# A change to a kernel

A Trainium2 kernel in raw Bass. Each change is traced through the code before it is run; then its result is given, and at the end why.

## The inputs

From the reference program:

~~~python
kernel_name = 'mk_macaron_d1_jaxref_r2_a7ff87'
~~~

The reference program's inputs, by name, type and shape:

~~~text
L0_attn_x: float32 [1, 4096, 1024]
L0_attn_W_in: float32 [2048, 1024]
L0_attn_conv_w: float32 [1024, 4]
L0_attn_conv_b: float32 [1024]
L0_attn_W_xproj: float32 [96, 1024]
L0_attn_W_dt: float32 [1024, 64]
L0_attn_b_dt: float32 [1024]
L0_attn_A_log: float32 [1024, 16]
L0_attn_Dskip: float32 [1024]
L0_attn_W_out: float32 [1024, 1024]
L0_ffn_weight: float32 [1024, 1024]
L0_ffn_bias: float32 [1024]
~~~

## The kernel

This version passes the check below. Parts that the changes do not touch are left out, as marked.

~~~python
from contextlib import ExitStack
import concourse.bass as bass
from concourse import mybir
ALU = mybir.AluOpType
ACT = mybir.ActivationFunctionType
AX_X = mybir.AxisListType.X
F32 = mybir.dt.float32
F16 = mybir.dt.float16
I32 = mybir.dt.int32
RADD = bass.bass_isa.ReduceOp.add
RABSMAX = bass.bass_isa.ReduceOp.absmax
P = 128
L, D = 4096, 1024
NS = 16
R = 64
G = D // P
HALF = 512
# ... lines 18 to 20 left out
T2 = 256
C2 = L // T2
TT2 = T2 // P
# ... lines 24 to 31 left out
def wait(eng, sem, count):
    if isinstance(count, int) and count <= 0:
        return
    eng.wait_ge(sem, count)
def wait_alone(eng, sem, count):
    if not isinstance(count, int):
        eng.wait_ge(sem, 1)
    wait(eng, sem, count)
def row_stats(dve, nc, row, stats, mv, vn, idle, chain, ready, read, k):
    for h in range(2):
        ins = nc.vector.bn_stats(stats[:, 6 * h:6 * h + 6], row[:, h * HALF:(h + 1) * HALF])
# ... lines 43 to 56 left out
def first_pass(nc, sem, ins, tern, wu_all, consts, ident, split_dram, dram):
    with ExitStack() as ctx:
        def sb(name, shape, dt=F32):
            return ctx.enter_context(nc.sbuf_tensor(name, shape, dt))
# ... lines 61 to 69 left out
        x1 = [sb(f"x1_{i}", [P, D]) for i in range(2)]
        xn = [sb(f"xn{i}", [P, D]) for i in range(2)]
        xt = sb("xt", [P, 2, G, P], F16)
        xz = [sb(f"xz{i}", [P, 2, 2, G, T2], F16) for i in range(2)]
# ... lines 74 to 85 left out
        dtu = [late2[:, (2 + i) * T1:(3 + i) * T1] for i in range(2)]
# ... lines 87 to 100 left out
        minus_half = consts["minus_half"]
        def bank(name, shape=(P, HALF)):
# ... lines 103 to 141 left out
        def last(k):
            return isinstance(k, int) and k + 1 >= L // P
# ... lines 144 to 153 left out
        def turned(k, f_on):
            if isinstance(k, int):
                return 0 < k <= L // P
            return f_on
        def had_u(i, j):
            before = i if j else i - 1
            return not isinstance(i, int) or 0 <= before < C1
        ITEMS, PER_STEP = 24, 3
        def w_items(i, j):
            if not isinstance(i, int) or i > 0:
# ... lines 164 to 180 left out
        with nc.Block() as block:
            @block.sync
            def _(sp):
# ... lines 184 to 189 left out
                def load_x(k, b, row):
                    wait_alone(sp, xn_done[0], k - 1)
                    wait_alone(sp, xb_done, k - 1)
                    sp.dma_start(xin[b][:], ins["x"][bass.ds(row, P), :]).then_inc(x_loaded[b], 16)
# ... lines 194 to 216 left out
                def s_stores(d, j, phase):
                    for v, kind, g in s_units(j, phase, "xcy") + s_units_before(j, phase):
                        if kind == "x":
                            wait_alone(sp, s_free[v % 2], d * NU + v // 2 + 1)
                            sp.dma_start(dram["b"][bass.ds(d * 2, 2)].rearrange("h n t -> n h t"),
                                         xdbl[R:R + NS, :].rearrange("n (h t) -> n h t", h=2)).then_inc(b_stored, 16)
                        if kind == "c":
                            wait_alone(sp, s_free[v % 2], d * NU + v // 2 + 1)
                            with nc.allow_non_contiguous_dma(reason="64 bytes a token"):
                                sp.dma_start(dram["ct"][bass.ds(d * T1, T1), :].rearrange("(t p) n -> p t n", p=P),
                                             ct[:]).then_inc(ct_stored, 16)
                        if kind == "y" and g % 2:
                            wait_alone(sp, s_free[v % 2], d * NU + v // 2 + 1)
                            sp.dma_start(dram["y0"][bass.ds(d * T1, T1), (g - 1) * P:(g + 1) * P].rearrange(
                                "(t p) n -> p t n", p=P), y0[g // 2 % 2]).then_inc(y0_stored[g // 2 % 2], 16)
                        if kind == "d":
                            wait_alone(sp, dt_done, d * G + g + 1)
                            wait_alone(sp, dtu_done, d * G + g + 1)
                            for name, tile in (("dt", dt), ("dtu", dtu)):
                                sp.dma_start(dram[name][bass.ds(d * 2, 2), :, g].rearrange("h p t -> p h t"),
                                             tile[g % 2][:].rearrange("p (h t) -> p h t", h=2)
                                             ).then_inc(dt_stored[g % 2], 16)
                def step(i, par, j, f_on, u_on, s_on):
# ... lines 240 to 247 left out
                    if j == 0 and turned(k, f_on):
                        for b in range(2):
                            wait_alone(sp, tr_split[1][b], k)
                        for a in range(2):
                            sp.dma_start(dram["xz"][bass.ds(i * 2, 2), a].rearrange("h p n -> p h n"),
                                         xz[par][:, a].rearrange("p h k t -> p h (k t)")).then_inc(xz_stored[par], 16)
                    if k == 2:
                        sp.wait_ge(const_done, 1)
                        sp.dma_start(dram["hb"], half_bias[:]).then_inc(hb_stored, 16)
                    if f_on:
                        wait_alone(sp, x1_done, k * 2 + 2)
                        sp.dma_start(dram["x1"][bass.ds(k * P, P), :], x1[j % 2][:]).then_inc(x1_stored[j % 2], 16)
# ... lines 260 to 275 left out
            def _(pool):
# ... lines 277 to 288 left out
                def s_work(d, dpar, j, phase):
                    for v, kind, g in s_units_before(j, phase):
# ... lines 291 to 293 left out
                        nc.gpsimd.tensor_tensor(dtu[g % 2], dt[g % 2][:], u[dpar][:, g, :], ALU.mult).then_inc(dtu_done, 1)
                def step(i, par, j, f_on, u_on, s_on):
                    k = (i + 1) * TT1 + j
                    if f_on:
# ... lines 298 to 300 left out
                        if isinstance(k, int) and k == 0:
                            pool.wait_ge(const_done, 1)
                        nc.gpsimd.tensor_tensor(x1[j % 2][:], xin[j % 2][:], half_bias[:], ALU.add).then_inc(xb_done, 1)
# ... lines 304 to 317 left out
            def _(act):
# ... lines 319 to 326 left out
                def u_work(i, g):
# ... lines 328 to 330 left out
                    nc.scalar.activation(up[g % 2][:, 3:3 + T1], p_u[g % 2][:], ACT.Copy,
                                         scale=consts["u_scale"]).then_inc(up_done, 1)
# ... lines 333 to 340 left out
                def s_work(d, j, phase):
                    for v, kind, g in s_units(j, phase, "xd"):
# ... lines 343 to 348 left out
                        if kind == "d":
# ... lines 350 to 352 left out
                            if isinstance(d, int) and d == 0:
# ... lines 354 to 360 left out
                            nc.scalar.activation(ex[g % 2], ex[g % 2], ACT.Exp, scale=-1.0).then_inc(exp_done, 1)
# ... lines 362 to 384 left out
                def step(i, par, j, f_on, u_on, s_on):
# ... lines 386 to 403 left out
                    if f_on:
                        normalise(1, x1[j % 2][:], k)
# ... lines 406 to 421 left out
            def _(dve):
# ... lines 423 to 443 left out
                def s_work(d, dpar, j, phase):
                    for v, kind, g in s_units(j, phase, "cy") + s_units_before(j, phase):
# ... lines 446 to 451 left out
                        if kind == "y":
                            wait(dve, s_full[v % 2], d * NU + v // 2 + 1)
                            wait(dve, y0_stored[g // 2 % 2], (d * 2 + g // 4) * 16)
                            if isinstance(d, int) and d == 0:
# ... lines 456 to 475 left out
                def link(ins_):
                    steps[0] += 1
                    ins_.then_inc(w_small, 1)
# ... lines 479 to 482 left out
                def prologue():
# ... lines 484 to 486 left out
                    for h in range(4):
                        dve.wait_ge(ffn_loaded[h], 16)
                        ins_ = nc.vector.tensor_reduce(part[:, 3, h:h + 1], ffn_stage[:, h * 2 * D:(h + 1) * 2 * D], AX_X,
                                                       ALU.add, apply_absolute_value=True)
                    link(ins_)
# ... lines 492 to 496 left out
                    nc.vector.tensor_scalar(consts["ffn_scale"], tmp[:, 3, 0:1], 0.5 / XS, None, ALU.mult)
# ... lines 498 to 508 left out
                def factor(m):
# ... lines 510 to 514 left out
                    if m == 0:
                        link(nc.vector.tensor_scalar(consts["u_scale"], tmp[:, 0, 1:2], 1.0 / (WS * XS), None, ALU.mult))
                    if m == 1:
                        link(nc.vector.tensor_scalar(consts["half_z"], tmp[:, 1, 1:2], 0.5 / (WS * XS), None, ALU.mult))
                    if m == 2:
                        link(nc.vector.tensor_scalar(consts["out_scale"], tmp[:, 2, 1:2], consts["half_z"], 1.0 / WS,
# ... lines 521 to 540 left out
                def step(i, par, j, f_on, u_on, s_on):
# ... lines 542 to 554 left out
                    if f_on:
                        wait(dve, xb_done, k + 1)
                        for h in range(2):
                            wait(dve, ffn_full, k * 2 + h + 1)
                            nc.vector.scalar_tensor_tensor(out=x1[j % 2][:, h * HALF:(h + 1) * HALF], in0=p_ffn[h][:],
                                                           scalar=consts["ffn_scale"],
                                                           in1=x1[j % 2][:, h * HALF:(h + 1) * HALF],
                                                           op0=ALU.mult, op1=ALU.add).then_inc(x1_done, 1)
                        wait(dve, x1_done, k * 2 + 2)
                        row_stats(dve, nc, x1[j % 2], stats[1], mv[1], vn[1], small[:, 41:42], ln_chain[1], stats_ready[1],
# ... lines 565 to 581 left out
            def _(pe):
# ... lines 583 to 594 left out
                def ffn(k):
                    wait(pe, x1_done, k * 2)
                    for h in range(2):
                        for g in range(G):
                            if h == 0 and g % 2 == 0 and isinstance(k, int) and k == 0:
# ... lines 600 to 602 left out
                            for a in range(2):
                                mm = nc.tensor.matmul(p_ffn[h][:], xt[:, a, g, :], tern[:, g, h * HALF:(h + 1) * HALF],
# ... lines 605 to 616 left out
                def s_work(d, dpar, j, phase):
                    for v, kind, g in s_units(j, phase):
                        wait(pe, s_free[v % 2], d * NU + v // 2)
                        ps = p_s[v % 2]
                        if kind == "x":
                            if isinstance(d, int) and d == 0:
# ... lines 623 to 644 left out
                def step(i, par, j, f_on, u_on, s_on):
                    k = (i + 1) * TT1 + j
                    if turned(k, f_on):
                        turn(1, k - 1)
                    if f_on:
                        ffn(k)
                    if s_on:
                        s_work(i - 1, 1 - par, j, 0)
                    if u_on:
                        if j == 0:
                            for b in range(2):
                                wait(pe, tr_split[1][b], i * TT1 + TT1)
                            if isinstance(i, int) and i == 0:
                                pe.wait_ge(w_item_done, 8)
                        u_product(i, par, 2 * j)
                    if s_on:
                        s_work(i - 1, 1 - par, j, 1)
                    if f_on and not last(k):
                        turn(0, k + 1)
                    if u_on:
                        u_product(i, par, 2 * j + 1)
                    if s_on:
                        s_work(i - 1, 1 - par, j, 2)
                        s_work(i - 1, 1 - par, j, 3)
                drive(pe, step, prologue)
def second_pass(nc, sem, ins, tern, consts, ident, split_dram, dram, out):
    with ExitStack() as ctx:
        def sb(name, shape, dt=F32):
            return ctx.enter_context(nc.sbuf_tensor(name, shape, dt))
        wz = sb("wz", [P, 2, G, D], F16)
        wo = sb("wo", [P, 2, G, D], F16)
        neg_a = sb("neg_a", [P, G, NS])
# ... lines 677 to 684 stand in the diff
        dbu = [sb(f"dbu{i}", [P, G, T2]) for i in range(2)]
        h = [sb(f"h{i}", [P, G, T2]) for i in range(2)]
        y = [[sb(f"y{i}{t}", [P, D]) for t in range(TT2)] for i in range(2)]
        xz = sb("xz_2", [P, 2, G, T2], F16)
        x1 = [sb(f"x1_2{t}", [P, D]) for t in range(TT2)]
        q = [sb(f"q{i}", [P, HALF]) for i in range(2 * TT2)]
# ... lines 691 to 697 stand in the diff
        stats, mv, vn, sn = small[:, 0:12], small[:, 12:14], small[:, 14:16], small[:, 16:18]
        gs = [small[:, 20 + 8 * t:28 + 8 * t] for t in range(TT2)]
        def banks(name, n, shape=(P, HALF)):
            return [ctx.enter_context(nc.psum_tensor(f"{name}{i}", list(shape), F32)) for i in range(n)]
        p_da = banks("p_da", 2)
        p_ht = banks("p_ht", TT2, (P, D))
        p_g = banks("p_g", 2)
        const_loaded, a_done = (sem(n) for n in ("const_loaded2", "a_done"))
# ... lines 706 to 713 stand in the diff
        b_loaded = [sem(f"b2_loaded{i}") for i in range(2)]
        xz_loaded = sem("xz2_loaded")
        x1_loaded = [sem(f"x1_2_loaded{t}") for t in range(TT2)]
        da_done, dbu_done, scan_done, carry_done = (sem(n) for n in ("da_done", "dbu_done", "scan_done", "carry_done"))
        ht_full = [sem(f"ht_full{t}") for t in range(TT2)]
        y_added = [sem(f"y_added{t}") for t in range(TT2)]
        g_full = [sem(f"g_full{i}") for i in range(2)]
        g_free = [sem(f"g_free{i}") for i in range(2)]
        th_done, gate_done = sem("th_done"), sem("gate_done")
        tok_chain, tok_scale, y_scaled, hi_done = (sem(n) for n in ("tok_chain", "tok_scale", "y_scaled", "hi2_done"))
        abs_summed = sem("y_abs_summed")
        minus_set, hi_taken = sem("minus_ident_set"), sem("hi2_taken")
        ln_chain, stats_ready, pow_done, scale_ready, xn_done = (
            sem(n) for n in ("ln2_chain", "stats2_ready", "pow2_done", "scale2_ready", "xn2_done"))
        xb_done = [sem(f"x1_bias_added{t}") for t in range(TT2)]
        o_stored = [sem(f"o_stored{i}") for i in range(2)]
        FFN = {0: [("f", 1, 0)], 1: [("f", 1, 1)]}
        OUT = {4: [("t", 0, 0), ("t", 0, 1)], 5: [("o", 0, 0)], 6: [("o", 0, 1)], 7: [("t", 1, 0), ("t", 1, 1)],
               8: [("o", 1, 0)], 9: [("o", 1, 1)], 10: [("n", 0, 0), ("n", 0, 1)], 13: [("f", 0, 0)],
               14: [("f", 0, 1)], 15: [("n", 1, 0), ("n", 1, 1)]}
        ZED = {2: [("z", 0, 0)], 3: [("z", 0, 1)], 11: [("z", 1, 0)], 12: [("z", 1, 1)]}
        HALVES = {("t", 0): 0, ("t", 1): 2, ("n", 0): 4, ("n", 1): 6}
        def halves_before(i, n):
            return [(j, kind, t) for on, j, kind, t in
                    ((flags(i)[1] and n == 5, i, "t", 0), (flags(i)[1] and n == 8, i, "t", 1),
                     (flags(i)[1] and n == 11, i, "n", 0), (flags(i)[0] and n == 0, i - 1, "n", 1)) if on]
        PARTED = tuple(range(1, NS))
        Y2_FIRST, MERGE = 2, NS
        Y_SUM, Y2_SUM = (1, 3, 5, 7, 9, 11, 13, MERGE, 15), (4, 6, 8, 10, 12, 14)
        SUMMED = tuple(n for n in PARTED if n != Y2_FIRST)
        def summed(c, n):
            if n in Y_SUM:
                return y_summed[c % 2], (c // 2 * len(Y_SUM) + Y_SUM.index(n) + 1) * 16
            return y2_summed, (c * len(Y2_SUM) + Y2_SUM.index(n) + 1) * 16
        def part_of(c, n):
            return c * len(SUMMED) + SUMMED.index(n)
        def flags(i):
            if isinstance(i, int):
                return 2 <= i, 1 <= i <= C2, i < C2
            return True, True, True
        def sequence(i):
            return [(n, *unit) for n in range(NS) for on, table in zip(flags(i), (FFN, OUT, ZED)) if on
                    for unit in table.get(n, [])]
        def base(i):
            if isinstance(i, int) and i < 2:
                return i * 2
            if isinstance(i, int) and i == C2 + 1:
                return base(C2) + 8
            return (i - 2) * 10 + 11
        def place(i, kind, t, x):
            at = [u[1:] for u in sequence(i)].index((kind, t, x))
            return at % 2, base(i) + at // 2
        def more(i):
            return not (isinstance(i, int) and i >= C2 - 1)
        def edge(i):
            return not (isinstance(i, int) and i + 2 >= C2)
        def drive(eng, body, prologue):
            prologue()
            for i in range(C2 + 2):
                body(i, i % 2)
        with nc.Block() as block:
            @block.sync
            def _(sp):
                def load_scan(c, par):
                    for t in range(TT2):
                        wait(sp, y_added[t], (c - 1) * NS)
                    with nc.allow_non_contiguous_dma(reason="64 bytes a token"):
# ... lines 781 to 795 stand in the diff
                        wait_alone(sp, g_full[b], m + 1)
                    for t in range(TT2):
                        sp.dma_start(y[par][t][:], dram["y0"][bass.ds(c * T2 + t * P, P), :]).then_inc(y_loaded[par], 16)
                def load_b(c, n):
                    wait_alone(sp, dbu_done, c * NS + n - NB)
                    s = n // NB % 2
                    sp.dma_start(bb[s][:].rearrange("p n t -> p (n t)"),
                                 dram["b"].rearrange("c n t -> c (n t)")[bass.ds(c, 1), n * T2:(n + NB) * T2]
                                 .to_broadcast([P, NB * T2])).then_inc(b_loaded[s], 16)
                def load_xz(c):
                    if not (isinstance(c, int) and c == 0):
                        b, m = place(c - 1, "z", 1, 1)
                        wait_alone(sp, g_full[b], m + 1)
                    for a in range(2):
                        sp.dma_start(xz[:, a].rearrange("p k t -> p (k t)"),
                                     dram["xz"][bass.ds(c, 1), a].rearrange("c p n -> p (c n)")).then_inc(xz_loaded, 16)
# ... lines 812 to 819 stand in the diff
                    if not (isinstance(c, int) and c < 2):
                        sp.wait_ge(edge_arg, 1)
                    with nc.allow_non_contiguous_dma(reason="a column"):
                        sp.dma_start(edge_dt[:, 0, :], dram["dt"][bass.ds(c, 1)].rearrange(
                            "c p g t -> p (c g) t")[:, :, 0]).then_inc(edge_loaded, 16)
                def load_w(k):
                    sp.dma_start((wz, wo)[k][:].rearrange("p a k m -> p (a k m)"), split_dram[k]).then_inc(w_loaded[k], 16)
                def prologue():
                    with nc.allow_non_contiguous_dma(reason="constants"):
                        sp.dma_start(neg_a[:], ins["A_log"].rearrange("(g p) n -> p g n", p=P)).then_inc(const_loaded, 16)
                    for f in range(2):
                        load_dt(0, 2 * f)
                        load_dt(0, 2 * f + 1)
                        load_dtu(0, f)
                    load_scan(0, 0)
                    load_b(0, 0)
                    load_edge(1)
                    load_y(0, 0)
                    load_xz(0)
# ... lines 839 to 845 stand in the diff
                        if z_on and n % NB == 0:
                            if n + NB < NS:
                                load_b(i, n + NB)
                            elif more(i):
                                load_b(i + 1, 0)
                        if isinstance(i, int) and i == 0 and n in (0, 5):
                            load_w(n // 5)
                        if z_on and more(i) and n == 2:
                            load_scan(i + 1, 1 - par)
                        if z_on and edge(i) and n == 6:
# ... lines 856 to 867 stand in the diff
                        if z_on and more(i) and n == 9:
                            load_y(i + 1, 1 - par)
                        if z_on and more(i) and n == 14:
                            load_xz(i + 1)
                drive(sp, body, prologue)
                for x in range(2):
                    sp.wait_ge(o_stored[x], 16 * C2 * TT2)
            @block.gpsimd
            def _(pool):
                def edge_argument(c, par):
                    wait(pool, edge_loaded, c * 16)
                    nc.gpsimd.tensor_tensor(factor[par][:], edge_dt[:].to_broadcast([P, NS, G]),
                                            neg_a[:].rearrange("p g n -> p n g"), ALU.mult).then_inc(edge_arg, 1)
                def prologue():
                    nc.gpsimd.memset(carry[:], 0.0).then_inc(carry_set, 1)
                    pool.wait_ge(a_done, 2)
                    pool.wait_ge(carry_set, 1)
                    edge_argument(1, 1)
                def times_b(i, par, n):
                    if n % NB == 0:
# ... lines 888 to 897 stand in the diff
                    wait(pool, carry_done, (i - 1) * NS + n + 1)
                    nc.gpsimd.tensor_tensor(state[:, :, 0], state[:, :, 0], carry[:, n, :], ALU.add).then_inc(dbu_done, 1)
                def keep(c, cpar, n):
                    wait(pool, scan_done, c * (NS * 4) + n * 4 + 4)
                    if n == 0 and not (isinstance(c, int) and c == C2 - 1):
                        wait(pool, edge_done, c + 1)
                    nc.gpsimd.tensor_tensor(carry[:, n, :], h[n % 2][:, :, T2 - 1], factor[1 - cpar][:, n, :],
                                            ALU.mult).then_inc(carry_done, 1)
                def add_part(c, cpar, n):
                    into, sums, done = (y[cpar][1], Y_SUM, y_summed[cpar]) if n in Y_SUM else (y2, Y2_SUM, y2_summed)
                    wait(pool, y_added[1], c * NS + n + 1)
                    if sums.index(n):
                        wait(pool, *summed(c, sums[sums.index(n) - 1]))
                    pool.dma_start(into[:], part[part_of(c, n) % 3][:], accum_op=ALU.add).then_inc(done, 16)
                def merge(c, cpar):
                    wait(pool, *summed(c, Y2_SUM[-1]))
                    wait(pool, *summed(c, Y_SUM[Y_SUM.index(MERGE) - 1]))
                    pool.dma_start(y[cpar][1][:], y2[:], accum_op=ALU.add).then_inc(y_summed[cpar], 16)
                def gate(c, cpar, t):
                    wait(pool, y_added[t], c * NS + NS)
                    if t:
                        wait(pool, *summed(c, Y_SUM[-1]))
                    for x in range(2):
                        b, m = place(c, "z", t, x)
                        wait(pool, g_free[b], m + 1)
                        half = y[cpar][t][:, x * HALF:(x + 1) * HALF]
                        nc.gpsimd.tensor_tensor(half, q[2 * t + x][:], half, ALU.mult).then_inc(gate_done, 1)
                def add_bias(c, t):
                    wait(pool, xn_done, c * TT2 + t + 1)
                    pool.dma_start(x1[t][:], dram["hb"], accum_op=ALU.add).then_inc(xb_done[t], 16)
                def body(i, par):
                    e_on, c_on, z_on = flags(i)
                    for n in range(NS):
                        if z_on:
                            if n >= 2:
                                keep(i, par, n - 2)
                            elif c_on:
# ... lines 935 to 937 left out
                                edge_argument(i + 2, par)
                            if n - 3 in SUMMED:
                                add_part(i, par, n - 3)
                        if e_on and n == 0:
                            add_bias(i - 2, 1)
                        if c_on:
                            if n in (0, 1, 3):
                                add_part(i - 1, 1 - par, {0: 13, 1: 14, 3: 15}[n])
                            if n in (2, 5):
                                gate(i - 1, 1 - par, n // 5)
                            if n == 2:
                                merge(i - 1, 1 - par)
                            if n in (10, 13):
                                row_scale(pool, nc, vn, consts["minus_half"], sn, stats_ready, pow_done, scale_ready,
                                          xn_done, (i - 1) * TT2 + n // 13)
                            if n == 12:
                                add_bias(i - 1, 0)
                drive(pool, body, prologue)
            @block.scalar
            def _(act):
                def prologue():
                    act.wait_ge(const_loaded, 16)
                    nc.scalar.activation(neg_a[:], neg_a[:], ACT.Exp).then_inc(a_done, 1)
                    act.wait_ge(a_done, 1)
                    nc.scalar.mul(neg_a[:], neg_a[:], -1.0).then_inc(a_done, 1)
                    act.wait_ge(a_done, 2)
                    act.wait_ge(da_zeroed, 4)
                    edge_decays(0, 1, 1)
                def edge_decays(m, par, count):
                    wait(act, edge_arg, m + count)
# ... lines 968 to 979 stand in the diff
                    if n == PARTED[0]:
                        wait(act, ct_loaded[par], (i - par) * 8 + 16)
                    if n == Y2_FIRST:
                        into = y2
                        if i:
                            wait(act, *summed(i - 1, MERGE))
                    else:
                        k = part_of(i, n)
                        into = part[k % 3]
                        if k >= 3:
                            wait(act, *summed((k - 3) // len(SUMMED), SUMMED[(k - 3) % len(SUMMED)]))
                    wait(act, ht_full[1], i * NS + n + 1)
                    nc.scalar.activation(into[:], p_ht[1][:], ACT.Copy, scale=ct[par][:, 1, n:n + 1]
                                         ).then_inc(y_added[1], 1)
                def tanh(i, t, x):
                    b, m = place(i, "z", t, x)
                    wait(act, g_full[b], m + 1)
                    wait(act, gate_done, (i - 1) * 4 + 2 * t + 2)
                    nc.scalar.activation(q[2 * t + x][:], p_g[b][:], ACT.Tanh, scale=consts["half_z"]).then_inc(th_done, 1)
                def high(i, kind, t):
                    for x in range(2):
                        b, m = place(i, kind, t, x)
                        wait(act, g_full[b], m + 1)
                        nc.scalar.activation(tokt[:, 0, 4 * x:4 * x + 4, :], p_g[b][:].rearrange("p (g t) -> p g t", g=4),
                                             ACT.Copy).then_inc(hi_done, 1)
                def low(i, kind, t):
                    for x in range(2):
                        b, m = place(i, kind, t, x)
                        wait(act, hi_taken, (i - 1) * 8 + HALVES[kind, t] + x + 1)
                        nc.scalar.activation(tokt[:, 1, 4 * x:4 * x + 4, :], p_g[b][:].rearrange("p (g t) -> p g t", g=4),
                                             ACT.Copy).then_inc(g_free[b], 1)
                def mean_abs(i, c, cpar, t):
                    wait(act, gate_done, c * 4 + 2 * t + 2)
                    wait(act, abs_summed, c * TT2 + t)
                    if t == 0 and not (isinstance(i, int) and i == 1):
                        wait(act, xn_done, c * TT2)
                        b, m = place(i - 1, "n", 1, 1)
# ... lines 1017 to 1019 left out
                def scale_y(c, cpar, t):
                    wait(act, tok_scale, c * TT2 + t + 1)
                    nc.scalar.activation(y[cpar][t][:], y[cpar][t][:], ACT.Copy, scale=gs[t][:, 3:4]).then_inc(y_scaled, 1)
                def normalise(i, c, t):
                    wait(act, scale_ready, c * TT2 + t + 1)
                    wait(act, abs_summed, c * TT2 + TT2)
                    if not (isinstance(i, int) and i == 1 and t == 0):
                        b, m = place(i if t else i - 1, "n", 1 - t, 1)
                        wait(act, g_full[b], m + 1)
                    nc.scalar.activation(xn[:], x1[t][:], ACT.Identity, bias=sn[:, 1:2], scale=sn[:, 0:1]).then_inc(xn_done, 1)
                def body(i, par):
                    e_on, c_on, z_on = flags(i)
                    c = i - 1
                    for n in range(NS):
                        for unit in halves_before(i, n):
                            low(*unit)
                        if z_on:
                            decays(i, par, n, (0, 1))
                        if c_on and n == 10:
                            normalise(i, c, 0)
                        if z_on and n in (3, 4, 12, 13):
                            tanh(i, n // 12, n - 3 if n < 12 else n - 12)
                        if z_on:
# ... lines 1043 to 1047 left out
                        if c_on and n == 0:
                            part_state(i - 1, 1 - par, NS - 1)
                        if c_on:
# ... lines 1051 to 1062 left out
            def _(dve):
                def prologue():
                    for b in range(2):
                        for k in range(2):
                            nc.vector.memset(p_da[b][:, k * T2:k * T2 + 1], 0.0).then_inc(da_zeroed, 1)
                    dve.wait_ge(da_zeroed, 4)
                    nc.vector.tensor_scalar(minus_ident[:], ident[:], -1.0, None, ALU.mult).then_inc(minus_set, 1)
                def scans(i, n, half):
                    if half == 0:
                        wait(dve, dbu_done, i * NS + n + 1)
                        wait(dve, carry_done, i * NS + n - 1)
                    for p in range(2 * half, 2 * half + 2):
                        wait(dve, da_done, i * (NS * 4) + n * 4 + p + 1)
                        nc.vector.tensor_tensor_scan(h[n % 2][:, 2 * p:2 * p + 2, :].rearrange("p g t -> p (g t)"), p_da[p % 2][:],
                                                     dbu[n % 2][:, 2 * p:2 * p + 2, :].rearrange("p g t -> p (g t)"),
                                                     0.0, ALU.mult, ALU.add).then_inc(scan_done, 1)
                def add_state(c, par, n, t):
                    if t and n in PARTED:
                        return
                    if n == 0:
                        wait(dve, y_loaded[par], (c - par) * 16 + 32)
                        wait(dve, ct_loaded[par], (c - par) * 8 + 16)
                    else:
                        wait(dve, y_added[t], c * NS + n)
                    wait(dve, ht_full[t], c * NS + n + 1)
                    nc.vector.scalar_tensor_tensor(out=y[par][t][:], in0=p_ht[t][:], scalar=ct[par][:, t, n:n + 1],
                                                   in1=y[par][t][:], op0=ALU.mult, op1=ALU.add).then_inc(y_added[t], 1)
                def add_state_before(i, par, n, t):
                    if n and flags(i)[2]:
                        add_state(i, par, n - 1, t)
                    if n == 0 and flags(i)[1]:
                        add_state(i - 1, 1 - par, NS - 1, t)
                def silu_part(i, t, x):
                    b, m = place(i, "z", t, x)
                    wait(dve, th_done, i * 4 + 2 * t + x + 1)
                    nc.vector.scalar_tensor_tensor(out=q[2 * t + x][:], in0=q[2 * t + x][:], scalar=1.0, in1=p_g[b][:],
                                                   op0=ALU.add, op1=ALU.mult).then_inc(g_free[b], 1)
                def add_product(i, t, x):
                    b, m = place(i, "o", t, x)
                    wait(dve, g_full[b], m + 1)
                    if x == 0:
                        wait(dve, x1_loaded[t], (i - 1) * 16 + 16)
                        wait(dve, tok_scale, (i - 1) * TT2 + t + 1)
                    half = x1[t][:, x * HALF:(x + 1) * HALF]
                    nc.vector.scalar_tensor_tensor(out=half, in0=p_g[b][:], scalar=gs[t][:, 4:5], in1=half,
                                                   op0=ALU.mult, op1=ALU.add).then_inc(g_free[b], 1)
# ... lines 1109 to 1119 stand in the diff
                    wait(dve, abs_summed, c * TT2 + t + 1)
                    nc.vector.tensor_scalar(gs[t][:, 0:1], gs[t][:, 0:1], TINY, None, ALU.max).then_inc(tok_chain, 1)
                    wait(dve, tok_chain, k + 1)
                    nc.vector.tensor_scalar(gs[t][:, 1:2].bitcast(I32), gs[t][:, 0:1].bitcast(I32), EXPONENT, None,
                                            ALU.bitwise_and).then_inc(tok_chain, 1)
                    wait(dve, tok_chain, k + 2)
                    nc.vector.reciprocal(gs[t][:, 2:3], gs[t][:, 1:2]).then_inc(tok_chain, 1)
                    nc.vector.tensor_scalar(gs[t][:, 4:5], gs[t][:, 1:2], consts["out_scale"], 1.0 / YS, ALU.mult, ALU.mult)
                    wait(dve, tok_chain, k + 3)
                    nc.vector.tensor_scalar(gs[t][:, 3:4], gs[t][:, 2:3], YS, None, ALU.mult).then_inc(tok_scale, 1)
                def body(i, par):
                    e_on, c_on, z_on = flags(i)
                    for n in range(NS):
                        if z_on:
                            scans(i, n, 0)
                            if n in (3, 4, 12, 13):
                                silu_part(i, n // 12, n - 3 if n < 12 else n - 12)
                        if c_on and n in (3, 6):
                            token_scale(i - 1, 1 - par, n // 6)
                        add_state_before(i, par, n, 0)
                        if c_on and n in (7, 10):
                            add_product(i, n // 10, 1)
                        if z_on:
                            scans(i, n, 1)
                        add_state_before(i, par, n, 1)
                        if c_on and n in (6, 9):
                            add_product(i, n // 9, 0)
                        if e_on and n in (1, 2):
                            finish(i, i - 2, 1, n - 1)
                        if c_on and n in (14, 15):
                            finish(i, i - 1, 0, n - 14)
                        if c_on:
                            if n in (8, 11):
                                t = n // 11
                                for x in range(2):
                                    b, m = place(i, "o", t, x)
                                    wait(dve, g_free[b], m + 1)
                                row_stats(dve, nc, x1[t], stats, mv, vn, small[:, 40:41], ln_chain, stats_ready,
                                          scale_ready, (i - 1) * TT2 + t)
                drive(dve, body, prologue)
            @block.tensor
            def _(pe):
                def turn_state(c, n):
                    wait(pe, scan_done, c * (NS * 4) + n * 4 + 4)
                    for t in range(TT2):
# ... lines 1165 to 1168 left out
                def unit(i, par, kind, t, x):
                    b, m = place(i, kind, t, x)
                    wait(pe, g_free[b], m)
                    cols = slice(x * HALF, (x + 1) * HALF)
                    n = 0
                    if kind in "tn":
                        if kind == "t":
                            src = y[1 - par][t]
                            wait(pe, y_scaled, (i - 1) * TT2 + t + 1)
                        else:
                            src = xn
                            wait(pe, xn_done, (i - 1) * TT2 + t + 1)
                        for k in range(4):
                            g = 4 * x + k
                            mm = nc.tensor.matmul(p_g[b][:, k * P:(k + 1) * P], src[:, g * P:(g + 1) * P], ident[:],
                                                  start=(k == 0), stop=(k == 3), is_transpose=True)
                    if kind == "f":
                        for a in range(2):
                            wait_evac(i - t, "n", t, a)
                        for g in range(G):
                            for a in range(2):
                                mm = nc.tensor.matmul(p_g[b][:], tokt[:, a, g, :], tern[:, g, cols],
                                                      start=(n == 0), stop=(n == 2 * G - 1))
                                n += 1
                    if kind == "o":
                        for a in range(2):
                            wait_evac(i, "t", t, a)
                        if isinstance(i, int) and i == 1:
                            pe.wait_ge(w_loaded[1], 16)
                        for g in range(G):
                            for ta, wa in ((0, 0), (0, 1), (1, 0)):
                                mm = nc.tensor.matmul(p_g[b][:], tokt[:, ta, g, :], wo[:, wa, g, cols],
                                                      start=(n == 0), stop=(n == 3 * G - 1))
                                n += 1
                    if kind == "z":
                        wait(pe, xz_loaded, i * 32 + 32)
                        if isinstance(i, int) and i == 0:
                            pe.wait_ge(w_loaded[0], 16)
                        for g in range(G):
                            for xa, wa in ((0, 0), (0, 1), (1, 0)):
                                mm = nc.tensor.matmul(p_g[b][:], xz[:, xa, g, t * P:(t + 1) * P], wz[:, wa, g, cols],
# ... lines 1210 to 1212 left out
                def take_high(i, kind, t):
                    if isinstance(i, int) and i == 1:
                        pe.wait_ge(minus_set, 1)
                    for x in range(2):
                        b, m = place(i, kind, t, x)
                        wait(pe, hi_done, (i - 1) * 8 + HALVES[kind, t] + x + 1)
                        nc.tensor.matmul(p_g[b][:], minus_ident[:], tokt[:, 0, 4 * x:4 * x + 4, :],
                                         start=False, stop=True, skip_group_check=True).then_inc(hi_taken, 1)
                def wait_evac(i, kind, t, a):
                    b, m = place(i, kind, t, a)
                    wait(pe, g_free[b], m + 1)
                def body(i, par):
                    e_on, c_on, z_on = flags(i)
                    seq = sequence(i)
                    for n in range(NS):
                        for half in halves_before(i, n):
                            take_high(*half)
                        if n and z_on:
                            turn_state(i, n - 1)
                        if n == 0 and c_on:
# ... lines 1233 to 1237 left out
def macaron_block(nc, ins, out):
    dram = {
        "x1": nc.dram_tensor("x1_scratch", [L, D], F32, kind="Internal").ap(),
        "xz": nc.dram_tensor("xz_scratch", [C2, 2, P, G * T2], F16, kind="Internal").ap(),
        "y0": nc.dram_tensor("y0_scratch", [L, D], F32, kind="Internal").ap(),
        "dt": nc.dram_tensor("dt_scratch", [C2, P, G, T2], F32, kind="Internal").ap(),
        "dtu": nc.dram_tensor("dtu_scratch", [C2, P, G, T2], F32, kind="Internal").ap(),
        "b": nc.dram_tensor("b_scratch", [C2, NS, T2], F32, kind="Internal").ap(),
        "hb": nc.dram_tensor("half_bias_scratch", [P, D], F32, kind="Internal").ap(),
        "ct": nc.dram_tensor("ct_scratch", [L, NS], F32, kind="Internal").ap(),
    }
    split = [nc.dram_tensor(f"{n}_split", [P, 2 * G * D], F16, kind="Internal").ap() for n in ("wz", "wo")]
    with ExitStack() as ctx:
        def sem(name):
            return ctx.enter_context(nc.semaphore(name))
        tern = ctx.enter_context(nc.sbuf_tensor("tern", [P, G, D], F16))
        ident = ctx.enter_context(nc.sbuf_tensor("ident", [P, P], F32))
        c = ctx.enter_context(nc.sbuf_tensor("consts", [P, 8], F32))
        consts = {n: c[:, k:k + 1] for k, n in enumerate(("ffn_scale", "u_scale", "half_z", "out_scale", "minus_half"))}
        with nc.sbuf_tensor("wu", [P, 2, G, D], F16) as wu_t:
            first_pass(nc, sem, ins, tern, wu_t[:], consts, ident, split, dram)
        second_pass(nc, sem, ins, tern, consts, ident, split, dram, out)
# ... lines 1260 to 1276 left out
~~~

## The check

Each version is built for the chip and then run in the instruction-level simulator with its race detector on. The run must end, and the outputs must be finite and agree with the reference within bounds. A version can fail by a data race, a semaphore race, a deadlock, NaN or inf, wrong values, a read of memory that it has not written, or a refusal by the build. The simulator fills memory that was never written with NaN and refuses most reads of bytes that still belong to an earlier tile.

## Change 1, to the kernel above

~~~diff
--- before.py
+++ after.py
@@ -677,8 +677,9 @@
         carry = sb("carry", [P, NS, G])
         edge_dt = sb("edge_dt", [P, 1, G])
         factor = [sb(f"carry_factor{i}", [P, NS, G]) for i in range(2)]
-        dt = sb("dt_", [P, G, T2])
-        dtu = sb("dtu_", [P, G, T2])
+        NR = 6
+        dt = [sb(f"dt_{k}", [P, 2, T2]) for k in range(NR)]
+        dtu = [sb(f"dtu_{k}", [P, G // 2, T2]) for k in range(3)]
         ct = [sb(f"ct_{i}", [P, TT2, NS]) for i in range(2)]
         NB = 2
         bb = [sb(f"bb{i}", [P, NB, T2]) for i in range(2)]
@@ -691,7 +692,6 @@
         tokt = sb("tokt", [P, 2, G, P], F16)
         minus_ident = sb("minus_ident", [P, P], F16)
         xn = sb("xn_2", [P, D])
-        o = [sb(f"o{i}", [P, HALF]) for i in range(2)]
         y2 = sb("y2", [P, D])
         part = [sb(f"y_part{i}", [P, D]) for i in range(3)]
         small = sb("small2", [P, 48])
@@ -706,8 +706,8 @@
         w_loaded = [sem("wz_loaded"), sem("wo_loaded")]
         carry_set, da_zeroed, product_done = sem("carry_set"), sem("da_zeroed"), sem("product_done")
         edge_loaded, edge_arg, edge_done = sem("edge_loaded"), sem("edge_arg"), sem("edge_done")
-        dt_loaded = [sem(f"dt2_pair_loaded{p}") for p in range(G // 2)]
-        dtu_loaded = [sem(f"dtu2_half_loaded{f}") for f in range(2)]
+        dt_loaded = [sem(f"dt2_pair_loaded{k}") for k in range(NR)]
+        dtu_loaded = [sem(f"dtu2_half_loaded{k}") for k in range(3)]
         ct_loaded = [sem(f"ct2_loaded{i}") for i in range(2)]
         y_summed, y2_summed = [sem(f"y{i}_part_summed") for i in range(2)], sem("y2_part_summed")
         y_loaded = [sem(f"y2_loaded{i}") for i in range(2)]
@@ -781,15 +781,17 @@
                         sp.dma_start(ct[par][:], dram["ct"][bass.ds(c * T2, T2), :].rearrange("(t p) n -> p t n", p=P)
                                      ).then_inc(ct_loaded[par], 16)
                 def load_dtu(c, f):
-                    if not (isinstance(c, int) and c == 0):
-                        wait_alone(sp, product_done, ((c - 1) * NS + NS - 1) * 2 + f + 1)
-                    sp.dma_start(dtu[:, 4 * f:4 * f + 4, :], dram["dtu"][bass.ds(c, 1), :, 4 * f:4 * f + 4].rearrange(
-                        "c p g t -> p (c g) t")).then_inc(dtu_loaded[f], 16)
+                    k = 2 * c + f
+                    if k >= 3:
+                        wait(sp, product_done, ((k - 3) // 2 * NS + NS - 1) * 2 + (k - 3) % 2 + 1)
+                    sp.dma_start(dtu[k % 3][:], dram["dtu"][bass.ds(c, 1), :, 4 * f:4 * f + 4].rearrange(
+                        "c p g t -> p (c g) t")).then_inc(dtu_loaded[k % 3], 16)
                 def load_dt(c, p):
-                    if not (isinstance(c, int) and c == 0):
-                        wait_alone(sp, da_done, (c - 1) * (NS * 4) + (NS - 1) * 4 + p + 1)
-                    sp.dma_start(dt[:, 2 * p:2 * p + 2, :], dram["dt"][bass.ds(c, 1), :, 2 * p:2 * p + 2].rearrange(
-                        "c p g t -> p (c g) t")).then_inc(dt_loaded[p], 16)
+                    k = 4 * c + p
+                    if k >= NR:
+                        wait(sp, da_done, ((k - NR) // 4 * NS + NS - 1) * 4 + (k - NR) % 4 + 1)
+                    sp.dma_start(dt[k % NR][:], dram["dt"][bass.ds(c, 1), :, 2 * p:2 * p + 2].rearrange(
+                        "c p g t -> p (c g) t")).then_inc(dt_loaded[k % NR], 16)
                 def load_y(c, par):
                     if not (isinstance(c, int) and c < 2):
                         b, m = place(c - 1, "t", 1, 1)
@@ -812,8 +814,7 @@
                 def load_x1(c, t):
                     if c:
                         for x in range(2):
-                            b, m = place(c + t, "f", t, x)
-                            wait(sp, g_free[b], m + 1)
+                            wait(sp, o_stored[x], ((c - 1) * TT2 + t + 1) * 16)
                     sp.dma_start(x1[t][:], dram["x1"][bass.ds(c * T2 + t * P, P), :]).then_inc(x1_loaded[t], 16)
                 def load_edge(c):
                     wait_alone(sp, edge_arg, c - 1)
@@ -839,7 +840,8 @@
                 def store(c, t, x):
                     b, m = place(c + 1 + t, "f", t, x)
                     wait(sp, g_free[b], m + 1)
-                    sp.dma_start(out[bass.ds(c * T2 + t * P, P), x * HALF:(x + 1) * HALF], o[x][:]).then_inc(o_stored[x], 16)
+                    sp.dma_start(out[bass.ds(c * T2 + t * P, P), x * HALF:(x + 1) * HALF],
+                                 x1[t][:, x * HALF:(x + 1) * HALF]).then_inc(o_stored[x], 16)
                 def body(i, par):
                     e_on, c_on, z_on = flags(i)
                     for n in range(NS):
@@ -856,12 +858,15 @@
                             load_edge(i + 2)
                         if e_on and n in (1, 2, 3):
                             store(i - 2, *{1: (0, 1), 2: (1, 0), 3: (1, 1)}[n])
-                        if c_on and n in (1, 7):
+                        if c_on and n in (3, 7):
                             load_x1(i - 1, n // 7)
+                        if z_on and more(i) and n == 11:
+                            load_dtu(i + 1, 0)
+                            for p in range(NR - 4):
+                                load_dt(i + 1, p)
                         if z_on and more(i) and n == 15:
-                            for f in range(2):
-                                load_dtu(i + 1, f)
-                            for p in range(G // 2):
+                            load_dtu(i + 1, 1)
+                            for p in range(NR - 4, 4):
                                 load_dt(i + 1, p)
                         if c_on and n == 15:
                             store(i - 1, 0, 0)
@@ -888,10 +893,11 @@
                         wait(pool, b_loaded[n // NB % 2], (i * (NS // NB // 2) + n // NB // 2 + 1) * 16)
                     state = dbu[n % 2]
                     for f in range(2):
+                        k = 2 * i + f
                         if n == 0:
-                            wait(pool, dtu_loaded[f], i * 16 + 16)
+                            wait(pool, dtu_loaded[k % 3], (k // 3 + 1) * 16)
                         wait(pool, scan_done, i * (NS * 4) + (n - 2) * 4 + 2 * f + 2)
-                        nc.gpsimd.tensor_tensor(state[:, 4 * f:4 * f + 4, :], dtu[:, 4 * f:4 * f + 4, :],
+                        nc.gpsimd.tensor_tensor(state[:, 4 * f:4 * f + 4, :], dtu[k % 3][:],
                                                 bb[n // NB % 2][:, n % NB:n % NB + 1, :].to_broadcast([P, G // 2, T2]),
                                                 ALU.mult).then_inc(product_done, 1)
                     wait(pool, product_done, (i * NS + n + 1) * 2)
@@ -968,12 +974,13 @@
                     nc.scalar.activation(factor[par][:], factor[par][:], ACT.Exp).then_inc(edge_done, 1)
                 def decays(i, par, n, pairs):
                     for p in pairs:
+                        m = 4 * i + p
                         if n == 0:
-                            wait(act, dt_loaded[p], i * 16 + 16)
+                            wait(act, dt_loaded[m % NR], (m // NR + 1) * 16)
                         wait(act, scan_done, i * (NS * 4) + n * 4 + p - 1)
                         for k in range(2):
                             g = 2 * p + k
-                            ins_ = nc.scalar.activation(p_da[p % 2][:, k * T2 + 1:(k + 1) * T2], dt[:, g, 1:], ACT.Exp,
+                            ins_ = nc.scalar.activation(p_da[p % 2][:, k * T2 + 1:(k + 1) * T2], dt[m % NR][:, k, 1:], ACT.Exp,
                                                         scale=neg_a[:, g, n:n + 1])
                         ins_.then_inc(da_done, 1)
                 def part_state(i, par, n):
@@ -1109,11 +1116,10 @@
                 def finish(i, c, t, x):
                     b, m = place(i, "f", t, x)
                     wait(dve, g_full[b], m + 1)
-                    wait(dve, o_stored[x], (c * TT2 + t) * 16)
                     if x == 0:
                         wait(dve, xb_done[t], (c + 1) * 16)
-                    nc.vector.scalar_tensor_tensor(out=o[x][:], in0=p_g[b][:], scalar=consts["ffn_scale"],
-                                                   in1=x1[t][:, x * HALF:(x + 1) * HALF],
+                    half = x1[t][:, x * HALF:(x + 1) * HALF]
+                    nc.vector.scalar_tensor_tensor(out=half, in0=p_g[b][:], scalar=consts["ffn_scale"], in1=half,
                                                    op0=ALU.mult, op1=ALU.add).then_inc(g_free[b], 1)
                 def token_scale(c, cpar, t):
                     k = (c * TT2 + t) * 3
~~~

### Trace

1. Hunks in order.
   - `dt` becomes six tiles [P, 2, T2] and `dtu` three tiles [P, 4, T2].
   - The two `o` tiles go.
   - `dt_loaded` becomes six semaphores and `dtu_loaded` three.
   - `load_dtu` and `load_dt` use rings indexed by k.
   - `load_x1` waits on `o_stored` instead of `g_free`.
   - `store` reads `x1[t]`.
   - `load_x1` for t=0 moves from n=1 to n=3, and half of the dt loads move to n=11.
   - `times_b` and `decays` read the rings.
   - `finish` loses its `o_stored` wait and writes `x1` in place.

2. Space. The growth is 4 + 4 - 4 = 4 KiB, and the second pass is fully listed, so it is added up.
   - In KiB: wz and wo 64, dt and dtu 24, bb 4, dbu and h 32, y 16, xz 8, x1 8, q 8, tokt 4, xn 4, y2 4, part 12, tern 16. That is 204 KiB, or 208896 bytes.
   - Small tiles in bytes: neg_a 512, carry 512, edge_dt 32, factor 1024, ct 256, minus_ident 256, small 192, ident 512, consts 32. That is 3328.
   - The total is 212224 bytes. The Trainium skill, on the SBUF page, gives about 208 KiB usable (224 less 16 of descriptor scratch). It fits with about 600 bytes to spare, since `wu` is released before `second_pass`.

3. Does the dtu ring reuse a slot too early? k = 2c + f.
   - The prologue loads k=0 and 1 with no wait. At i=0, n=11, `load_dtu(1, 0)` has k=2 and a fresh slot.
   - At n=15, k=3 takes slot 0 and waits for `product_done` of (0*16+15)*2 + 0 + 1 = 31. Pool increments twice per n, f=0 first, so 31 is the last f=0 product of chunk 0, the last reader of k=0.
   - At i=1, n=11, k=4 takes slot 1 and waits for 32, the last f=1 product of chunk 0.
   - At i=14, n=15, k=31 waits for (14*16+15)*2+1, the last f=0 product of chunk 14, which read k=28. The formula holds to the end.
   - Pool waits `(k // 3 + 1) * 16` on `dtu_loaded[k % 3]`: k=3 waits for 32. The previous load into that slot was consumed before the next was issued, so each slot semaphore has one DMA in flight.

4. The dt ring, k = 4c + p.
   - Chunk 0 fills 0 to 3; k=4 and 5 at n=11 are fresh.
   - k=6 at n=15 waits for `da_done` of 15*4 + 0 + 1 = 61, the end of pair 0 at n=15; k=7 waits for 62.
   - At i=1, n=11, k=8 waits for (0*16+15)*4 + 2 + 1 = 63, already behind.
   - `decays` waits `(m // NR + 1) * 16`: m=6 waits for 32 in slot 0. This agrees. `ins_.then_inc(da_done, 1)` sits on the second of two activations, and ScalarE is strict FIFO by the skill's queue note.
   - The shapes match: `dt[m % NR][:, k, 1:]` is 255 columns, and the DMA destination [P, 2, T2] equals the "p (c g) t" view. Nothing is read before it is loaded.

5. Can the SP queue deadlock at the moved places?
   - At n=3 the `store` calls precede `load_x1`. `load_x1(i-1, 0)` needs stores (i-2, 0, 0), issued at n=15 of body i-1, and (i-2, 0, 1), issued at n=1.
   - `load_x1(i-1, 1)` at n=7 needs the stores issued at n=2 and n=3.
   - VectorE first needs `x1_loaded[0]` in `add_product` at n=6. The n=3 store waits for `finish` at n=2. No cycle shows.

6. `finish` in place. x1[t] is read by `normalise` (xn_done), then gets the bias from `add_bias`, which waits for `xn_done`. `finish` waits `xb_done[t]` at x=0, and x=1 follows on the same engine on the other half. `store` waits for `g_free[b]` of m+1, incremented by that same `finish`. The in-place operand is legal: one PSUM input and one SBUF input, exactly aliased. This closes.

7. What did the removed line `wait(dve, o_stored[x], (c * TT2 + t) * 16)` order? It made `finish` of (c, t, x) follow completion of every earlier store on `o_stored[x]`, and `store` follows `finish` through `g_free`. So at most one DMA per `o_stored[x]` was in flight. Is anything left to do that?
   - Take i=3. Body 2 at n=15 issued store (1, 0, 0). Body 3 issues (1, 0, 1) at n=1, (1, 1, 0) at n=2 and (1, 1, 1) at n=3. Their only waits are `wait(sp, g_free[b], m + 1)`.
   - Those come from `finish` of (1, 1, x), whose waits now are `g_full` and `xb_done`. Neither depends on store (1, 0, x) being complete.
   - So both (1, 0, 0) and (1, 1, 0) may be in flight on `o_stored[0]`, and (1, 0, 1) and (1, 1, 1) on `o_stored[1]`.

8. Is an intermediate value awaited in that state? `load_x1(2, 0)` at n=3 waits `o_stored[x]` >= ((2-1)*2 + 0 + 1)*16 = 48.
   - Chunk 0 accounts for 32, known complete from `load_x1(1, 1)`, which waited for 32. The next 16 are meant to come from store (1, 0, x).
   - Store (1, 1, x), already issued, adds 16 more to the same semaphore. Its early engine increments can fill the count. The Trainium skill, on the DMA page, says that two DMAs in flight sharing one semaphore let such a wait pass before the first has landed, and that DMAs of one issuing engine do not complete in order.
   - If 48 is met by a mix, the load is issued while store (1, 0, x) may still be in flight. So any data hazard would be a consequence of the ambiguous wait.
   - Could SP issue order save it? No: the wait stands after all four stores in program order, for every i from 2 on where c is nonzero.

9. `load_x1(c, 1)` waits for the full total, (2c)*16, with nothing later issued, so it is unambiguous. The final `16 * C2 * TT2` is a total as well.

10. Weighing. The rings, space and queue order close. The fault is the `load_x1(c, 0)` wait on a semaphore with two unordered stores outstanding, first met at i=2: stores (0, 0, x) and (0, 1, x) with threshold 16. It is present in the program on every schedule as unordered increments to an awaited value. The forecast is a semaphore race report.

Verdict before the run: it fails with a semaphore race (chance of passing: 12 in 100).

### Result

The version failed with a semaphore race.

~~~text
SemaphoreRace: SP (I-9973) waits for semaphore $234 o_stored1 >= 16, which can be met by SP (I-9961) (incremented it to 16) and also by SP (I-9970) (incremented it to 32): on hardware the wait may pass after either.
~~~

## Trying a fix

Steps 8 and 10 found it. The SP wait I-9973 is `load_x1(1, 0)` on `o_stored1` >= 16; I-9961 and I-9970 are stores (0, 0, 1) and (0, 1, 1). Each `store` must wait for the earlier stores on its semaphore, which needs no new semaphore.

~~~diff
--- before.py
+++ after.py
@@ -839,4 +839,5 @@
                     load_xz(0)
                 def store(c, t, x):
+                    wait(sp, o_stored[x], (c * TT2 + t) * 16)
                     b, m = place(c + 1 + t, "f", t, x)
                     wait(sp, g_free[b], m + 1)
~~~

Store (0, 1, 1) now follows the 16 of store (0, 0, 1), so its increment comes after those that I-9973 counts. The same holds for both halves and every chunk. Each new wait names only stores already issued, so SP cannot block on its own later work. No semaphore or SBUF byte is added. The remaining risk is a second fault in the rings or the in-place `finish` that this message hid; their counts close in the trace. Chance of passing: 88 in 100.

The patched version passed the check.

The run confirms that ordered stores clear the report; the patched version was not run on a chip. The patch cures the fault and gives up the overlap of two stores on one `o_stored[x]`. "Each `store` must wait" is too strong: a t=0 store's wait is already met through `load_x1(c, 1)`, and a semaphore per (t, x) in the declaration, `store`, `load_x1` and the tail would do instead.

## Why change 1 failed

An increment that a wait does not count is safe when it is ordered after the wait or after the increments counted, and here it was ordered after neither. Before the change, the `finish` wait gave that order and `load_x1` waited for `g_free`. On a chip too the wait need not prove that store (0,0,1) has finished reading `x1[0]` before the load overwrites it. Actual corruption was not run.

The trace in hindsight. Steps 7 and 8 decided it: the removed `finish` wait leaves two stores outstanding, and an intermediate count is then awaited. Step 8 traces the later load with threshold 48; step 10 names the first trip, i=2 with threshold 16. The space total of 212224 bytes, the ring waits 31, 32, 61 to 63 and the totals of step 9 recount correctly.

The message reports only x=1, though `load_x1` waits for x=0 first; it does not bear out step 10's claim for x=0. The patched version keeps the rings, space and in-place `finish`, so the closings in steps 2 to 6 held under the check, though no run tested those hunks alone. The fault shows in the printed lines of `store`, `load_x1` and `finish`; the counts in steps 3 and 4 also rest on the call of `times_b` and a further call of `decays`, which likely stand in left-out lines.

To carry over. When a buffer is dropped and its reuse wait removed, check whether that wait also kept a single DMA in flight on a completion semaphore. A later wait for an intermediate count on that semaphore can then be met in more than one way; that order restored, the uncounted increments ordered after the wait, or one semaphore per store in flight cures it.
